# A change to a kernel

A Trainium2 kernel in Tile. Each change is traced through the code before it is run; then its result is given, and at the end why.

## The inputs

The reference program's inputs, by name, type and shape:

~~~text
x: float32 [8, 2048, 256]
adj: int32 [2048, 2048]
L0_gnn_Wq: float32 [256, 256]
L0_gnn_bq: float32 [256]
L0_gnn_Wk: float32 [256, 256]
L0_gnn_bk: float32 [256]
L0_gnn_Wv: float32 [256, 256]
L0_gnn_bv: float32 [256]
L0_gnn_Wo: float32 [256, 256]
L0_gnn_bo: float32 [256]
L0_gnn_gamma: float32 [256]
L0_gnn_beta: float32 [256]
L1_gnn_W: float32 [256, 256]
L1_gnn_a: float32 [128]
~~~

## The kernel

This version passes the check below. Parts that the changes do not touch are left out, as marked.

~~~python
from contextlib import ExitStack
import concourse.bass as bass
import concourse.tile as tile
from concourse import mybir
from concourse.masks import make_identity
from concourse._compat import with_exitstack
F32 = mybir.dt.float32
BF16 = mybir.dt.bfloat16
I32 = mybir.dt.int32
FP8 = mybir.dt.float8e5
AF = mybir.ActivationFunctionType
ALU = mybir.AluOpType
PSUM = bass.MemoryType.PSUM
P = 128
EPS = 1e-5
GONE = -float(2**53)
NEG_MAX = -3.0e38
EDGE = 80.0
FULL = 57344.0
def bcast(ap, axis, n):
    ap = ap.unsqueeze(axis)
    shape = list(ap.shape)
    shape[axis] = n
    return ap.broadcast_to(shape)
def mean_rstd(nc, small, mv, n, tag):
    rstd = small.tile([P, n], F32, tag=tag, name=tag)
    nc.vector.tensor_scalar(rstd, mv[:, :, 1], EPS, None, ALU.add)
    nc.scalar.activation(rstd, rstd, AF.Sqrt)
    nc.vector.reciprocal(rstd, rstd)
    return rstd
def row_stats(nc, small, mv, row):
    st = small.tile([P, 6], F32, tag="st", name="st")
    nc.vector.bn_stats(st, row)
    nc.vector.bn_aggr(mv, st)
# ... lines 35 to 37 left out
):
    nc = tc.nc
    B, N, F = x.shape
    H = 4
    DH = F // H
    QB = 512
    HALF = 2 * QB
    NQB = N // QB
    NKT = N // P
    NCH = N // 256
    NT = QB // P
    FC = F // P
    const = ctx.enter_context(tc.tile_pool(name="const_l", bufs=1))
    big = ctx.enter_context(tc.tile_pool(name="big", bufs=2))
    small = ctx.enter_context(tc.tile_pool(name="small", bufs=2))
    ctx.enter_context(tc.manual_schedule())
    first_layer = ctx.enter_context(ExitStack())
    weights_of = first_layer.enter_context(tc.tile_pool(name="first_e", bufs=10))
    psum = first_layer.enter_context(tc.tile_pool(name="first_psum", bufs=1, space=PSUM))
    rest = []
    def pair(dtype=F32):
        n = QB if dtype == F32 else 2 * QB
        return psum.tile([P, 2, n], dtype, tag="big", name="big", bufs=3)
    def banks(name):
        return [psum.tile([P, QB], F32, tag=f"both{k}", name=name) for k in range(2)]
    def aux(dtype=F32):
        return rest[0][:, 1, :] if rest else pair(dtype)[:, 0, :]
    def heads_tile(name, tag, bufs=2):
        return big.tile([P, 2, QB], F32, tag=tag, name=name, bufs=bufs)
    def load(rows, blk, queue=nc.sync):
        xb = big.tile([P, NT, F], F32, tag="x", name="x", bufs=3)
        queue.dma_start(xb, rows[blk * QB : (blk + 1) * QB, :].rearrange("(t p) f -> p t f", p=P))
        return xb
    def ahead(rows, queue):
        coming = load(rows, 0, queue)
        for blk in range(NQB):
            xb = coming
            if blk + 1 < NQB:
                coming = load(rows, blk + 1, queue)
            yield xb
    power = const.tile([P, 1], F32, tag="power", name="power")
    nc.vector.memset(power, -0.5)
    def norms():
        rstd = small.tile([P, NKT], F32, tag="rstd", name="rstd", bufs=3)
        off = small.tile([P, NKT], F32, tag="off", name="off", bufs=3)
        return rstd, off
    def roots(mv, rstd, off, of):
        nc.gpsimd.tensor_scalar(rstd[:, of], mv[:, of, 1], EPS, None, ALU.add)
        nc.gpsimd.tensor_tensor(rstd[:, of], rstd[:, of], power.broadcast_to([P, of.stop - of.start]), ALU.pow)
        nc.gpsimd.tensor_scalar(off[:, of], mv[:, of, 0], -1.0, None, ALU.mult)
        nc.gpsimd.tensor_tensor(off[:, of], off[:, of], rstd[:, of], ALU.mult)
    def normal(xb, blk, two, norm):
        rstd, off = norm
        hs = []
        for t in (2 * two, 2 * two + 1):
            n = blk * NT + t
            h = big.tile([P, F], F32, tag="h", name="h", bufs=3)
            nc.scalar.activation(
                h, xb[:, t, :], AF.Relu, scale=rstd[:, n : n + 1], bias=off[:, n : n + 1]
            )
            hs.append(h)
        return hs
    def narrow(to, lhsT, rhs, start, stop):
        for j in range(0, P, 32):
            nc.tensor.matmul(to[j : j + 32], lhsT[:, j : j + 32], rhs, start=start, stop=stop)
    def flip(to, tile):
        nc.tensor.transpose(to, tile, ident)
    def turn(hs, two, hT):
        ps = aux().rearrange("p (t c r) -> p c t r", t=2, c=FC)
        for u in range(2):
            for c in range(FC):
                flip(ps[:, c, u, :], hs[u][:, c * P : (c + 1) * P])
        nc.scalar.copy(
            hT[:, :, two * 256 : (two + 1) * 256].rearrange("p c (t r) -> p c t r", t=2), ps
        )
    def block_turned(xb, blk, norm, hT):
        hs = normal(xb, blk, 0, norm)
        yield True
        turn(hs, 0, hT)
        hs = normal(xb, blk, 1, norm)
        yield
        turn(hs, 1, hT)
        yield
# ... lines 121 to 133 left out
    aside = []
    quiet = []
    here = [-3]
    def later(k=1):
        n = here[0]
        while here[0] < n + k:
            yield False
    def tick():
        moved = False
        for steps_of in list(quiet):
            got = next(steps_of, quiet)
            if got is quiet:
                quiet.remove(steps_of)
            moved = moved or got is not False
        return moved
    def advance(all_of=True, mask_first=False):
        moved = all_of and tick()
        for steps_of in sorted(aside, key=lambda steps_of: mask_first and steps_of is not all_limits):
            got = next(steps_of, aside)
            if got is aside:
                aside.remove(steps_of)
            moved = moved or got is not False
            if got is None:
                if here[0] < 0:
                    aside.append(aside.pop(aside.index(steps_of)))
                break
        return moved
    def drain(until=lambda: False):
        while not until() and advance():
            pass
    limit = const.tile([P, NQB, NKT, QB], FP8, tag="limit", name="limit")
    below = const.tile([P, NQB, 2 * NT], I32, tag="below", name="below")
    made = []
    identb = const.tile([P, P], BF16, tag="identb", name="identb")
    nc.vector.tensor_copy(identb, ident)
    ones = const.tile([P, 32], F32, tag="ones", name="ones")
    nc.vector.memset(ones, 1.0)
    adj_in = [big.tile([P, 1024], I32, tag="kv", name="adj_in", bufs=12) for _ in range(3)]
    masks = big.tile([P, 2, 1024], BF16, tag="kv", name="masks", bufs=12)
    def limits():
        parts = [(qb, t, half) for qb in range(NQB) for t in range(NT) for half in range(2)]
        def fetch(k):
            qb, t, half = parts[k]
            q0 = qb * QB + t * P
            raw = adj_in[k % 3]
            nc.sync.dma_start(raw, adj[q0 : q0 + P, half * 1024 : (half + 1) * 1024])
            return raw
        def cast(k):
            m = masks[:, k % 2, :]
            nc.scalar.copy(m, raws[k])
            qb, t, half = parts[k]
            nc.vector.tensor_reduce(
                below[:, qb, 2 * t + half : 2 * t + half + 1], raws[k], mybir.AxisListType.X, ALU.min
            )
            return m
# ... lines 189 to 192 left out
        for k, (qb, t, half) in enumerate(parts):
# ... lines 194 to 198 left out
            nc.vector.tensor_scalar(
                limit[:, qb, half * 8 : (half + 1) * 8, t * P : (t + 1) * P],
                ps, 0.0, 0.5, ALU.not_equal, ALU.subtract, saturate=False,
            )
            if k + 1 < len(parts):
                m = cast(k + 1)
            if (t, half) == (NT - 1, 1):
                made.append(qb)
            yield
            while here[0] < 0 and made:
                yield False
    qkv, norm_of = {}, {}
    TURN = (1, NCH - 2, 2 * NCH - 2, 3 * NCH + 1)
    def first_of(b):
        return (b - 1) * NQB * NCH
    def block(b, blk, xb, turned, qs, ks, vs):
        def due(*slots):
            return b == 0 or here[0] >= first_of(b) + slots[blk]
        while not due(*TURN):
            yield False
        hT = big.tile([P, FC, QB], F32, tag="hT", name="hT", bufs=1)
        yield from block_turned(xb, blk, norm_of[b], hT)
        turned.append(blk)
        while b == 1 and len(made) < NQB:
            yield False
        for name in ("qkv" if blk == 2 else "kvq"):
            while not due(*{
                "k": (0, 0, 3 * NCH - 1, 3 * NCH + 1),
                "v": (0, 0, 3 * NCH + 1, 3 * NCH + 3),
# ... lines 228 to 230 left out
            if name == "v":
                r = big.tile([P, NT, F], F32, tag="kv", name="v", bufs=12)
                for two in range(NT // 2):
                    nc.scalar.copy(r[:, 2 * two : 2 * two + 2, :], sides(wT["v"], two, hT))
                    if two == 1:
                        vs.append(r)
                    yield
                continue
            if name == "q":
                r = big.tile([P, FC, QB], F32, tag="q", name="qT", bufs=4)
            else:
                r = big.tile([P, FC, QB], F32, tag="kv", name="kT", bufs=12)
            for oc in range(FC):
# ... lines 244 to 252 left out
                nc.scalar.activation(
                    r[:, oc, :], ps, AF.Identity, bias=bcol[name][:, oc : oc + 1], scale=PART[name]
                )
                if oc == FC - 1:
                    (qs if name == "q" else ks).append(r)
                yield
    def batch(b):
        qkv[b] = ([], [], [])
        rstd, off = norm_of[b] = norms()
        mv = small.tile([P, NKT, 2], F32, tag="mv", name="mv", bufs=1)
        ready, turned = [], []
        def slot():
            n = here[0]
            while b and here[0] < n + 1:
                yield False
        def statistics():
            for blk in range(NQB):
                while (
                    here[0] < first_of(b) + TURN[blk] - 2 or len(turned) < blk
                    if b
                    else blk > len(turned) + 1
                ):
                    yield False
# ... lines 276 to 281 left out
                yield from slot()
                ready.append(xb)
        quiet.append(statistics())
        for blk in range(NQB):
            while len(ready) <= blk:
                yield False
            yield from block(b, blk, ready[blk], turned, *qkv[b])
    first_batch, all_limits = batch(0), limits()
    next(first_batch)
    for _ in range(2):
        next(quiet[0])
    PART = {"q": 0.5 / EDGE, "k": 1.0}
    wT = {}
    for name, w in (("q", Wq), ("k", Wk), ("v", Wv), ("o", Wo)):
        raw = big.tile([P, FC, F], F32, tag="c", name="w_raw")
# ... lines 297 to 299 left out
        if name == "o":
            got = big.tile([P, FC, F], F32, tag="c", name="w_halves")
# ... lines 302 to 307 left out
        wT[name] = const.tile([P, FC, F], F32, tag=f"w{name}", name=f"w{name}")
        for ic in range(FC):
            ps = aux()[:, :F]
            for oc in range(FC):
                nc.tensor.transpose(
                    ps[:, oc * P : (oc + 1) * P], raw[:, oc, ic * P : (ic + 1) * P], ident
                )
            nc.scalar.copy(wT[name][:, ic, :], ps)
    bcol = {}
    for name, v in (("q", bq), ("k", bk)):
        bcol[name] = const.tile([P, FC], F32, tag=f"b{name}", name=f"b{name}")
# ... lines 319 to 321 left out
    for name, v in (("o", bo), ("gamma", gamma), ("beta", beta)):
        brow[name] = const.tile([P, F], F32, tag=f"r{name}", name=f"r{name}")
        nc.sync.dma_start(brow[name], v.partition_broadcast(P))
    bv_col = small.tile([P, 2], F32, tag="bv", name="bv", bufs=1)
# ... lines 326 to 329 left out
    spread_bv = big.tile([P, 2, P], F32, tag="h", name="spread_bv", bufs=3)
    nc.vector.tensor_copy(spread_bv, bcast(bv_col, 2, P))
    def bias():
        ps = aux()[:, :F]
        for s in range(2):
            nc.tensor.matmul(
                ps, spread_bv[:, s, :], wT["o"][:, s, :], start=(s == 0), stop=(s == 1)
            )
        nc.vector.scalar_tensor_tensor(brow["o"], ps, float(NCH), brow["o"], ALU.mult, ALU.add)
        yield
    def scores(qb, kt, hp, qs, ks):
# ... lines 341 to 350 left out
        e = weights_of.tile([P, 2, QB], F32, tag="E", name="E")
# ... lines 352 to 355 left out
    def exponential(e):
        nc.scalar.activation(e, e, AF.Exp, scale=0.25 * EDGE)
    def weigh(kt, part, es, vs, both, first):
        for h in range(H):
            mine = slice(h * DH + 32 * part, h * DH + 32 * part + 32)
            nc.tensor.matmul(
                both[part][32 * h : 32 * h + 32, :],
                vs[kt // NT][:, kt % NT, mine],
                es[h // 2][:, h % 2, :],
                start=first,
                stop=not first,
            )
    def add_up(es, sums):
        for h in range(H):
            nc.tensor.matmul(
                sums[32 * h : 32 * h + 32, :], ones, es[h // 2][:, h % 2, :], start=True, stop=True
            )
    def divide(sums):
        s = big.tile([P, QB], F32, tag="s", name="s", bufs=1)
        nc.scalar.copy(s, sums)
        got = small.tile([P, 16], F32, tag="sum", name="sum")
        nc.sync.dma_start(got, s[0:P:32, :].rearrange("h (j i) -> h j i", i=16))
        return got
    def spread(got):
        nc.vector.reciprocal(got, got)
        held = dram.tile([H, QB], F32, tag="inv", name="inv", bufs=3)
        nc.sync.dma_start(held.rearrange("h (j i) -> (h j) i", i=16), got)
        r = big.tile([P, QB], F32, tag="r", name="r", bufs=1)
        for h in range(H):
            nc.sync.dma_start(r[32 * h : 32 * h + 32, :], held[h, :].partition_broadcast(32))
        return r
    def accumulate(acc, both, r, first):
        to = acc if first else heads_tile("c", "c")
        for part in range(2):
            nc.vector.tensor_tensor(to[:, part, :], both[part], r, ALU.mult)
        if not first:
            nc.gpsimd.tensor_tensor(acc, acc, to, ALU.add)
    def finish(b, qb, acc):
        rstd, off = norm_of[b]
# ... lines 395 to 399 left out
        o = big.tile([P, NT, F], F32, tag="o", name="o")
        for t in range(NT):
            i = qb * NT + t
            nc.scalar.activation(
                o[:, t, :], xb[:, t, :], AF.Relu, scale=rstd[:, i : i + 1], bias=off[:, i : i + 1]
            )
        nc.gpsimd.tensor_tensor(o, o, bcast(brow["o"], 1, NT), ALU.add)
        yield True
        while here[0] < n + 3:
            yield False
        mv = small.tile([P, NT, 2], F32, tag="mv2", name="mv2")
        for two in range(NT // 2):
            ps = aux().rearrange("p (t f) -> p t f", t=2)
            for u in range(2):
                t = 2 * two + u
                for part in range(2):
                    narrow(
                        ps[:, u, :],
                        acc[:, part, t * P : (t + 1) * P],
                        wT["o"][:, part, :],
                        start=(part == 0),
                        stop=(part == 1),
                    )
            mine = o[:, 2 * two : 2 * two + 2, :]
            nc.vector.tensor_tensor(mine, mine, ps, ALU.add)
        yield
        for t in range(NT):
            row_stats(nc, small, mv[:, t, :], o[:, t, :])
        rstd2 = small.tile([P, NT], F32, tag="rstd2", name="rstd2")
        off2 = small.tile([P, NT], F32, tag="off2", name="off2")
        roots(mv, rstd2, off2, slice(0, NT))
        yield from later()
        for t in range(NT):
            nc.scalar.activation(
                o[:, t, :], o[:, t, :], AF.Identity,
                scale=rstd2[:, t : t + 1], bias=off2[:, t : t + 1],
            )
        for k in range(3):
            if k == 1:
                xb = load(x[b], qb)
            yield from later()
            more = (bcast(brow["gamma"], 1, NT), bcast(brow["beta"], 1, NT), xb)[k]
            nc.gpsimd.tensor_tensor(o, o, more, ALU.add if k else ALU.mult)
        nc.gpsimd.dma_start(
            x1[b][qb * QB : (qb + 1) * QB, :].rearrange("(t p) f -> p t f", p=P), o
        )
        yield from later()
        for t in range(NT):
            row_stats(nc, small, moments[:, b, qb * NT + t, :], o[:, t, :])
        yield True
    shared, following, near = {}, {}, []
    moments = const.tile([P, B, NKT, 2], F32, tag="moments", name="moments")
    least = const.tile([P, B, H], F32, tag="least", name="least")
    spans = const.tile([P, B, 2 * H], F32, tag="spans", name="spans")
    def sources_of(W, a):
        w = const.tile([P, FC, F], F32, tag="wq", name="w")
        nc.sync.dma_start(w, W.rearrange("(c p) f -> p c f", p=P))
        a_sb = big.tile([P, 4, DH], F32, tag="h", name="a", bufs=3)[:, :2, :]
        nc.sync.dma_start(a_sb, a.rearrange("(s d) -> s d", s=2).partition_broadcast(P))
        yield True
        wa = const.tile([P, FC, 32], F32, tag="wa", name="wa")
        nc.gpsimd.memset(wa, 0.0)
        for ic in range(FC):
            for s in range(2):
                prod = big.tile([P, H, DH], F32, tag="h", name="prod", bufs=3)
                nc.gpsimd.tensor_tensor(
                    prod, w[:, ic, :].rearrange("p (h d) -> p h d", h=H), bcast(a_sb[:, s, :], 1, H), ALU.mult
                )
                yield from later(2)
                nc.vector.tensor_reduce(
                    wa[:, ic, H * s : H * s + H], prod, mybir.AxisListType.X, ALU.add
                )
        shared["w"], shared["wa"] = w, wa
    def sources(held, h, **place):
        es = []
        for half in range(2):
            e = big.tile([P, HALF], F32, name="es", **place)
            nc.sync.dma_start(
                e,
                held[h, 2 * half : 2 * half + 2, :, :]
                .rearrange("b c p -> (b c p)")
                .partition_broadcast(P),
            )
            es.append(e)
        return es
    def preparation(b):
        w, wa = shared["w"], shared["wa"]
        rstd, off = norms()
        roots(moments[:, b], rstd, off, slice(0, NKT))
        norm = rstd, off
        yield True
        er = const.tile([P, NQB, P], F32, tag="wv", name="er")
        hTs = []
        for blk, xb in enumerate(ahead(x1[b], nc.sync if b else nc.gpsimd)):
            if blk == 0:
                yield from later(0 if b else 2)
                yield True
            hT = big.tile([P, FC, QB], F32, tag="kv", name="hT1", bufs=12)
            yield from block_turned(xb, blk, norm, hT)
            ps = aux()[:, :P]
            for ic in range(FC):
                for c in range(NT):
# ... lines 502 to 507 left out
                    )
            nc.scalar.copy(er[:, blk, :], ps)
            hTs.append(hT)
            yield
        ends = small.tile([P, 2], F32, tag="ends", name="ends")
        nc.vector.tensor_reduce(ends[:, 0:1], er, mybir.AxisListType.XY, ALU.max)
        nc.vector.tensor_reduce(ends[:, 1:2], er, mybir.AxisListType.XY, ALU.min)
        held = dram.tile([2 * H, NQB, NT, P], F32, tag=f"er{b}", name=f"er{b}")
        for c in range(NT):
            nc.sync.dma_start(held[:, :, c, :], er[32 * c : 32 * c + 2 * H, :, :])
        bounds = dram.tile([P, 2], F32, tag=f"ends{b}", name=f"ends{b}")
        nc.sync.dma_start(bounds, ends)
        yield from later()
        gm = big.tile([P, P, 2], F32, tag="h", name="gm", bufs=3)
# ... lines 522 to 524 left out
        for _ in range(3):
            yield True
        top = small.tile([P, 2 * H], F32, tag="top", name="top")
        low = small.tile([P, 2 * H], F32, tag="bottom", name="bottom")
        each = gm.rearrange("p (c k) s -> p s k c", k=32)
        nc.vector.tensor_reduce(top, each[:, 0, : 2 * H, :], mybir.AxisListType.X, ALU.max)
        nc.vector.tensor_reduce(low, each[:, 1, : 2 * H, :], mybir.AxisListType.X, ALU.min)
        off_s = small.tile([P, H], F32, tag="off_s", name="off_s")
        nc.scalar.activation(off_s, top[:, :H], AF.Copy, scale=-0.8)
        off_d = small.tile([P, H], F32, tag="off_d", name="off_d")
        nc.scalar.activation(off_d, top[:, H:], AF.Copy, scale=-1.0)
        nc.gpsimd.tensor_tensor(spans[:, b, :], top, low, ALU.subtract)
        nc.gpsimd.tensor_tensor(least[:, b, :], top[:, :H], low[:, H:], ALU.add)
        yield True
        ps = aux().rearrange("p (b k) -> p b k", k=P)
        for blk in range(NQB):
            flip(ps[:, blk, :], er[:, blk, :])
        ed = ps.rearrange("p b (c k) -> p (b c) k", k=32)[:, :, H : 2 * H]
        far = small.tile([P, NKT, H], F32, tag="far", name="far")
        nc.vector.scalar_tensor_tensor(far, ed, -0.8, bcast(off_s, 1, NKT), ALU.mult, ALU.add)
        logs = small.tile([P, NKT // 2, 2, H], F32, tag="logs", name="logs", bufs=1)
        nc.vector.tensor_tensor(
            logs.rearrange("p n s h -> p (n s) h"), ed, bcast(off_d, 1, NKT), ALU.add
        )
        yield
        quot = small.tile([P, NKT // 2, H], F32, tag="quot", name="quot")
        nc.gpsimd.tensor_tensor(quot, logs[:, :, 0, :], logs[:, :, 1, :], ALU.subtract)
        nc.scalar.activation(far, far, AF.Exp)
        share = small.tile([P, NKT // 2, 2, H], F32, tag="share", name="share")
        nc.scalar.activation(share, logs, AF.Exp)
        yield True
        nc.scalar.activation(quot, quot, AF.Exp)
        yield True
        if b == 0:
            following[0] = sources(held, 0, tag="q", bufs=4)
        while b == 0 and here[0] < (B - 1) * NQB * NCH + 3 * NCH + 4:
            yield False
        qn = []
        flat = share.rearrange("p n s h -> p (n s) h")
        for blk in range(NQB):
            q = big.tile([P, NT, F], F32, tag="kv", name="qn", bufs=12)
            for two in range(2):
                ps = sides(w, two, hTs[blk])
                n = blk * NT + 2 * two
                nc.vector.tensor_tensor(
                    q[:, 2 * two : 2 * two + 2, :].rearrange("p t (h d) -> p (t h) d", h=H),
                    ps.rearrange("p t (h d) -> p (t h) d", h=H),
                    bcast(flat[:, n : n + 2, :].rearrange("p t h -> p (t h)"), 2, DH),
                    ALU.mult,
                )
                if two == 1:
                    qn.append(q)
                if blk == NQB - 1 and two == 1:
                    shared[b] = qn, held, off_s, far, quot, flat
                yield
    def fill(qb):
        while here[0] < (B - 1) * NQB * NCH + qb * NCH + NCH - 1:
            yield False
        for two in range(NKT // 2):
            mine = limit[:, qb, 2 * two : 2 * two + 2, :]
            nc.scalar.activation(mine, mine, AF.Relu, scale=2.0 * FULL, saturate=False)
            yield True
    def last_batch():
        yield from batch(B - 1)
        yield from sources_of(W, a)
        yield from preparation(0)
    steps = [(b, qb, c) for b in range(B) for qb in range(NQB) for c in range(NCH)]
    aside += [first_batch, all_limits]
    for _ in range(6):
        advance()
    aside.append(bias())
    accs = {}
    def prepared(step):
        b, qb, c = step
        drain(lambda: qb in made and b in qkv and len(qkv[b][1]) > c // 2 and len(qkv[b][0]) > qb)
        qs, ks, _ = qkv[b]
        tiles = [[scores(qb, 2 * c + k, hp, qs, ks) for hp in range(2)] for k in range(2)]
# ... lines 602 to 607 left out
        for hp in range(2):
            both = heads_tile("add", "add")
            nc.gpsimd.tensor_tensor(both, tiles[0][hp], tiles[1][hp], ALU.add)
            added.append(both)
        yield added
    weights = {}
    for n in range(-2, len(steps)):
        here[0] = n
        if n >= 0:
            b, qb, c = steps[n]
            if n == 0:
                aside.sort(key=lambda steps_of: steps_of is all_limits)
            b1 = 1 if n == 1 else b + 2 if (qb, c) == (NQB - 1, NCH - 2) else B
            if b1 < B:
                aside.append(batch(b1) if b1 + 1 < B else last_batch())
            if b == B - 1 and c == NCH - 2:
                aside.append(fill(qb))
            drain(lambda: len(qkv[b][2]) > c // 2)
            both = banks("both")
            def contexts(k):
                for part in range(2):
                    weigh(2 * c + k, part, weights[n][0][k], qkv[b][2], both, k == 0)
            contexts(0)
        if n < NQB * NCH or qb == NQB - 1 or qb == 0 and c < NCH // 2:
            advance(n < 0)
        coming = prepared(steps[n + 2]) if n + 2 < len(steps) else iter(())
        weights[n + 2] = [next(coming, None)]
        inside = -1 <= n < len(steps) - 1
        if inside:
            sums = pair()[:, 0, :]
            add_up(weights[n + 1][1], sums)
            got = divide(sums)
        weights[n + 2].append(next(coming, None))
        if n >= 0:
            contexts(1)
            if c == 0:
                accs[qb] = heads_tile("acc", "acc")
            accumulate(accs[qb], both, r, c == 0)
            weights.pop(n)
            if c == NCH - 1:
                quiet.append(finish(b, qb, accs[qb]))
        if inside:
            r = spread(got)
        advance(mask_first=0 <= n < NCH)
    inverse_most = const.tile([P, 4 * B], F32, tag="most", name="most")
    def nears(near, es, h, off_s):
        for half in range(2):
            nc.scalar.activation(
                near[:, 2 * half : 2 * half + 2, :].rearrange("p b q -> p (b q)"),
                es[half], AF.Exp, scale=0.8, bias=off_s[:, h : h + 1],
            )
    def clipped(jt, h, near, far, edge):
        e = second_e.tile([P, NQB, QB], F32, tag="e", name="e")
        for of in (slice(0, 2), slice(2, 4)) if edge else (slice(0, 4),):
            nc.vector.scalar_tensor_tensor(
                e[:, of, :], near[:, of, :], far[:, jt, h : h + 1], limit[:, of, jt, :],
                ALU.max, ALU.min,
            )
        return e
    def weigh_rows(jt, h, e, qn, acc):
        for part in range(2):
            own = slice(h * DH + 32 * part, h * DH + 32 * part + 32)
            for blk in range(NQB):
                nc.tensor.matmul(
                    acc[part][32 * blk : 32 * blk + 32, :],
                    qn[jt // NT][:, jt % NT, own],
                    e[:, blk, :],
                    start=(jt == 0),
                    stop=(jt == NKT - 1),
                )
    def add_up_rows(jt, blocks, for_sums, den, first, last):
        for blk in range(NQB):
            nc.tensor.matmul(
                den[32 * blk : 32 * blk + 32, :],
                for_sums[:, jt, :],
                blocks[blk],
                start=first,
                stop=last,
            )
    def column(to, h):
        return to[:, h * DH : (h + 1) * DH].rearrange("(n p) d -> p n d", p=P)
    def ending(k, cT, dT):
        b, h = passes[k]
        xs = big.tile([P, NKT, DH], F32, tag="acc", name="xh")
        nc.sync.dma_start(xs, column(x1[b], h))
        yield True
        ps = aux().rearrange("p (c k) -> p c k", c=NT)
        for c in range(NT):
            flip(ps[:, c, :], dT[:, c * P : (c + 1) * P])
        r = small.tile([P, NT, NQB], F32, tag="inverse", name="inverse")
        nc.vector.reciprocal(r, ps.rearrange("p c (b k) -> p c b k", k=32)[:, :, :, 0])
        nc.vector.tensor_reduce(
            inverse_most[:, k : k + 1], r.rearrange("p c b -> p (c b)"), mybir.AxisListType.X, ALU.max
        )
        yield
        z = big.tile([P, NQB, NT, DH], F32, tag="c", name="z")
        for part in range(2):
            ps = aux().rearrange("p (t f) -> p t f", t=NT)
            for t in range(NT):
                flip(ps[:, t, :], cT[:, part, t * P : (t + 1) * P])
            nc.vector.tensor_tensor(
                z[:, :, :, 32 * part : 32 * part + 32].rearrange("p b t d -> p t b d"),
                ps.rearrange("p t (b d) -> p t b d", d=32),
                bcast(r, 3, 32),
                ALU.mult,
            )
            yield
        low = big.tile([P, NQB, NT, DH], F32, tag="c", name="low")
        for half in range(2):
            of = slice(2 * half, 2 * half + 2)
            xh = xs[:, half * (NKT // 2) : (half + 1) * (NKT // 2), :].rearrange("p n d -> p (n d)")
            zh, lh = (i[:, of, :, :].rearrange("p b t d -> p (b t d)") for i in (z, low))
            nc.scalar.activation(lh, zh, AF.Relu, scale=-1.0)
            nc.scalar.activation(lh, lh, AF.Exp, scale=-1.0)
            nc.scalar.activation(zh, zh, AF.Relu)
            nc.scalar.activation(xh, xh, AF.Copy, bias=-1.0)
            yield True
            nc.gpsimd.tensor_tensor(zh, zh, lh, ALU.add)
            nc.gpsimd.tensor_tensor(xh, xh, zh, ALU.add)
            yield True
        nc.sync.dma_start(column(out[b], h), xs)
    LAG = 2
    SINGLE = (3, NKT // 2 - 1)
    first_layer.close()
    second_e = ctx.enter_context(tc.tile_pool(name="second_e", bufs=5))
    psum = ctx.enter_context(tc.tile_pool(name="second_psum", bufs=1, space=PSUM))
    near = psum.tile([P, NQB, QB], F32, tag="near", name="near")
    rest.append(psum.tile([P, 2, QB], F32, tag="rest", name="rest"))
    passes = [(b, h) for b in range(B) for h in range(H)]
    rounds = [(k, jt) for k in range(len(passes)) for jt in range(NKT)]
    drain(lambda: 0 in shared)
    def begun(k, jt):
        b, h = passes[k]
        if jt == 0:
            nears(near, following.pop(k), h, shared[b][2])
        return clipped(jt, h, near, shared[b][3], jt in (0, NKT - 1))
    ready = [begun(*rounds[0]), begun(*rounds[1])]
    due, ts, acc, den, before = [], None, None, None, None
    for s, (k, jt) in enumerate(rounds):
        here[0] = len(steps) + s // 4
        b, h = passes[k]
        qn, held, off_s, far, quot, share = shared[b]
        if s + 2 < len(rounds):
            ready.append(begun(*rounds[s + 2]))
        now = ready.pop(0)
        if jt == 0:
            acc = banks("acc1")
            for_sums = big.tile([P, NKT, 32], F32, tag="sr"[k % 2], name="for_sums", bufs=1)
            nc.scalar.copy(for_sums, bcast(share[:, :, h], 2, 32))
            if h == 0 and b + 1 < B:
                aside.append(preparation(b + 1))
        if jt == (2 if k % 4 < 3 else 8) and k + 1 < len(passes):
            b1, h1 = passes[k + 1]
            drain(lambda: b1 in shared)
            following[k + 1] = sources(shared[b1][1], h1, tag="add")
        weigh_rows(jt, h, now, qn, acc)
        m = jt // 2
        if m in SINGLE:
            due.append((s, jt, [now[:, blk, :] for blk in range(NQB)]))
        elif jt % 2 == 0:
            ts = []
            for half in range(2):
                t = heads_tile("t", "q", 4)
                nc.scalar.activation(
                    t, now[:, 2 * half : 2 * half + 2, :], AF.Copy, scale=quot[:, m, h : h + 1]
                )
                ts.append(t)
        else:
            for half in range(2):
                nc.gpsimd.tensor_tensor(
                    ts[half], ts[half], now[:, 2 * half : 2 * half + 2, :], ALU.add
                )
            due.append((s + LAG, jt, [ts[blk // 2][:, blk % 2, :] for blk in range(NQB)]))
        if jt == NKT - 1:
            cT = big.tile([P, 2, QB], F32, tag="hT", name="cT", bufs=1)
            for part in range(2):
                nc.scalar.copy(cT[:, part, :], acc[part])
        for entry in [entry for entry in due if entry[0] <= s]:
            due.remove(entry)
            _, j, blocks = entry
            if j == 1:
                den = rest[0][:, 0, :]
            add_up_rows(j, blocks, for_sums, den, j == 1, j == NKT - 1)
        if jt == NKT - 1:
            dT = const.tile([P, QB], F32, tag="wk", name="dT")
            nc.scalar.copy(dT, den)
            aside.insert(0, ending(k, cT, dT))
        if jt != NKT - 3:
            advance()
    drain()
    bad = small.tile([P, 4], F32, tag="bad", name="bad", bufs=1)
    worst = small.tile([P, 4], F32, tag="worst", name="worst", bufs=1)
    nc.vector.tensor_reduce(worst[:, 0:1], spans, mybir.AxisListType.XY, ALU.max)
    nc.vector.tensor_reduce(worst[:, 1:2], least, mybir.AxisListType.XY, ALU.min)
    nc.vector.tensor_reduce(worst[:, 2:3], inverse_most, mybir.AxisListType.X, ALU.max)
    lowest = small.tile([P, 1], I32, tag="lowest", name="lowest", bufs=1)
    nc.vector.tensor_reduce(lowest, below, mybir.AxisListType.XY, ALU.min)
    nc.vector.tensor_copy(worst[:, 3:4], lowest)
    for k, (bound, op) in enumerate(
        ((60.0, ALU.is_gt), (-12.0, ALU.is_lt), (1e26, ALU.is_gt), (0.0, ALU.is_lt))
    ):
        nc.vector.tensor_scalar(bad[:, k : k + 1], worst[:, k : k + 1], bound, None, op)
    ps = aux()
    nc.tensor.matmul(ps[:1, :4], ones[:, 0:1], bad, start=True, stop=True)
    total = small.tile([1, 1], F32, tag="total", name="total", bufs=1)
    nc.vector.tensor_reduce(total, ps[:1, :4], mybir.AxisListType.X, ALU.add)
    nc.vector.tensor_scalar(verdict, total, 0.0, None, ALU.is_gt)
@with_exitstack
def gat_layer(ctx, tc, x1, adj, W, a, out, ident):
    nc = tc.nc
    B, N, F = out.shape
    H = 4
    D = F // H
    BLK = 512
    NB = N // BLK
    NT = BLK // P
    NI = N // P
    FC = F // P
    const = ctx.enter_context(tc.tile_pool(name="a_const", bufs=1))
    rows = ctx.enter_context(tc.tile_pool(name="a_rows", bufs=5))
    wide = ctx.enter_context(tc.tile_pool(name="a_wide", bufs=3))
    work = ctx.enter_context(tc.tile_pool(name="a_work", bufs=2))
    small = ctx.enter_context(tc.tile_pool(name="a_small", bufs=4))
    ps_big = ctx.enter_context(tc.tile_pool(name="a_ps_big", bufs=2, space=PSUM))
    ps_pj = ctx.enter_context(tc.tile_pool(name="a_ps_pj", bufs=1, space=PSUM))
    ps_o = ctx.enter_context(tc.tile_pool(name="a_ps_o", bufs=2, space=PSUM))
    def load_x(b, blk):
        xb = rows.tile([P, NT, F], F32, tag="x", name="x")
        nc.sync.dma_start(
            xb, x1[b][blk * BLK : (blk + 1) * BLK, :].rearrange("(t p) f -> p t f", p=P)
        )
        return xb
    first = [load_x(0, blk) for blk in range(NB)]
    w_sb = const.tile([P, FC, F], F32, tag="w", name="w")
    nc.sync.dma_start(w_sb, W.rearrange("(c p) f -> p c f", p=P))
    a_src = const.tile([P, 2], F32, tag="a_src", name="a_src")
    nc.vector.memset(a_src, 0.0)
    a_col = const.tile([P, 1], F32, tag="a_col", name="a_col")
# ... lines 846 to 849 left out
    a_dst = const.tile([P, P], F32, tag="a_dst", name="a_dst")
    nc.vector.tensor_copy(a_dst, a_col.broadcast_to([P, P]))
    mask = []
    for i in range(NI):
        raw = wide.tile([P, N], I32, tag="wide", name="adj_in")
        nc.sync.dma_start(raw, adj[i * P : (i + 1) * P, :])
        m = const.tile([P, N], BF16, tag=f"mask{i}", name=f"mask{i}")
        nc.vector.tensor_scalar(m, raw, 0.0, GONE, ALU.is_le, ALU.mult)
        mask.append(m)
    def pj():
        return ps_pj.tile([P, 1024], F32, tag="pj", name="pj")
    def project(xb):
        mv = small.tile([P, NT, 2], F32, tag="mv", name="mv", bufs=2)
# ... lines 863 to 866 left out
        for t in range(NT):
            h = work.tile([P, F], F32, tag="h", name="h")
            nc.vector.tensor_scalar(h, xb[:, t, :], mv[:, t, 0:1], 0.0, ALU.subtract, ALU.max)
            nc.scalar.activation(h, h, AF.Copy, scale=rstd[:, t : t + 1])
            for c in range(FC):
                nc.tensor.transpose(
                    ps[:, c, t * P : (t + 1) * P], h[:, c * P : (c + 1) * P], ident
                )
        hT = work.tile([P, FC, BLK], F32, tag="hT", name="hT", bufs=1)
        nc.scalar.copy(hT, ps)
        ps = pj().rearrange("p (t f) -> p t f", t=NT)
        for t in range(NT):
# ... lines 879 to 886 left out
        qn = rows.tile([P, NT, F], F32, tag="qn", name="qn", bufs=7)
        nc.vector.tensor_copy(qn, ps)
        ps = pj().rearrange("p (c f) -> p c f", c=2)
        for oc in range(FC):
# ... lines 891 to 898 left out
        qT = rows.tile([P, FC, BLK], F32, tag="qT", name="qT", bufs=4)
        nc.scalar.copy(qT, ps)
        ps = pj()[:, : NT * H].rearrange("p (t h) -> p t h", h=H)
        for t in range(NT):
# ... lines 903 to 910 left out
        es = small.tile([P, NT, H], F32, tag="es", name="es", bufs=8)
        nc.vector.tensor_scalar(es, ps, 0.8, None, ALU.mult)
        return xb, qn, qT, es
    def destinations(h, blocks):
        own = slice((h % 2) * D, (h % 2 + 1) * D)
        ed = work.tile([P, N], F32, tag="ed", name="ed")
        ed02 = work.tile([P, N], F32, tag="ed02", name="ed02")
        for two in range(NB // 2):
            ps = pj()
            for k in range(2):
                nc.tensor.matmul(
                    ps[:, k * BLK : (k + 1) * BLK],
                    a_dst[own, :],
                    blocks[2 * two + k][2][own, h // 2, :],
                    start=True,
                    stop=True,
                )
            cols = slice(two * 1024, (two + 1) * 1024)
            nc.vector.tensor_copy(ed[:, cols], ps)
            nc.scalar.activation(ed02[:, cols], ps, AF.Copy, scale=0.2)
        return ed, ed02
    def attend(h, i, ed, ed02, blocks):
        es = blocks[i // NT][3]
        e = wide.tile([P, N], F32, tag="wide", name="e")
        nc.vector.scalar_tensor_tensor(
            e, ed, es[:, i % NT, h : h + 1], ed02, ALU.add, ALU.max
        )
        top = small.tile([P, 1], F32, tag="top", name="top")
        nc.vector.tensor_tensor_reduce(
            e, e, mask[i], 1.0, NEG_MAX, ALU.add, ALU.max, top
        )
        nc.vector.tensor_scalar(top, top, -1.0, None, ALU.mult)
        return e, top
    def exponentials(e, top):
        den = small.tile([P, 1], F32, tag="den", name="den")
        nc.scalar.activation(e, e, AF.Exp, bias=top, accum_out=den)
        return den
    def turn(e):
        eT = []
        for half in range(2):
            ps = ps_big.tile([P, 8, P], F32, tag="eT", name="eT_ps")
            for k in range(8):
                j = half * 8 + k
                nc.tensor.transpose(ps[:, k, :], e[:, j * P : (j + 1) * P], ident)
            t = wide.tile([P, 8, P], F32, tag="eT", name="eT")
            nc.scalar.copy(t, ps)
            eT.append(t)
        return eT
    def weigh(h, eT, blocks):
        ps = ps_o.tile([P, D], F32, tag="o", name="o_ps")
        for j in range(NI):
            nc.tensor.matmul(
                ps,
                eT[j // 8][:, j % 8, :],
                blocks[j // NT][1][:, j % NT, h * D : (h + 1) * D],
                start=(j == 0),
                stop=(j == NI - 1),
            )
        return ps
    def finish(b, h, i, ps, den, blocks):
        r = small.tile([P, 1], F32, tag="r", name="r")
        nc.vector.reciprocal(r, den)
        lo = small.tile([P, D], F32, tag="lo", name="lo", bufs=2)
        hi = small.tile([P, D], F32, tag="hi", name="hi", bufs=2)
        nc.vector.tensor_scalar(lo, ps, r, 0.0, ALU.mult, ALU.min)
        nc.vector.tensor_scalar(hi, ps, r, 0.0, ALU.mult, ALU.max)
        nc.scalar.activation(lo, lo, AF.Exp)
        nc.gpsimd.tensor_scalar(lo, lo, -1.0, None, ALU.add)
        nc.gpsimd.tensor_tensor(hi, hi, lo, ALU.add)
        xb = blocks[i // NT][0]
        mine = xb[:, i % NT, h * D : (h + 1) * D]
        nc.gpsimd.tensor_tensor(mine, mine, hi, ALU.add)
        if h == H - 1 and i % NT == NT - 1:
            blk = i // NT
            nc.gpsimd.dma_start(
                out[b, blk * BLK : (blk + 1) * BLK, :].rearrange("(t p) f -> p t f", p=P), xb
            )
    blocks = [project(xb) for xb in first]
    steps = [(h, i) for h in range(H) for i in range(NI)]
    last = len(steps) - 1
    for b in range(B):
        eds = {0: destinations(0, blocks)}
        e, top = attend(*steps[0], *eds[0], blocks)
        den = exponentials(e, top)
        weighed = None
        following = []
        for n, (h, i) in enumerate(steps):
            if n < last:
                h1, i1 = steps[n + 1]
                e1, top1 = attend(h1, i1, *eds[h1], blocks)
            eT = turn(e)
            if n < last:
                den1 = exponentials(e1, top1)
            if n:
                finish(b, *steps[n - 1], *weighed, blocks)
            weighed = weigh(h, eT, blocks), den
            if i == NI // 2 and h + 1 < H:
                eds[h + 1] = destinations(h + 1, blocks)
            if h == H - 1 and i in (5, 9, 13) and b + 1 < B:
                following.append(project(load_x(b + 1, len(following))))
            e, den = e1, den1
        finish(b, *steps[last], *weighed, blocks)
        if b + 1 < B:
            following.append(project(load_x(b + 1, len(following))))
        blocks = following
@with_exitstack
def adj_preln_kernel(
# ... lines 1018 to 1020 left out
):
    nc = tc.nc
    B, N, F = x.shape
    const = ctx.enter_context(tc.tile_pool(name="const", bufs=1))
    dram = ctx.enter_context(tc.tile_pool(name="dram", bufs=1, space=bass.MemoryType.DRAM))
    ident = const.tile([P, P], F32, tag="ident", name="ident")
    make_identity(nc, ident)
    x1 = [dram.tile([N, F], F32, tag=f"x1_{b}", name=f"x1_{b}") for b in range(B)]
    verdict = const.tile([1, 1], I32, tag="verdict", name="verdict")
# ... lines 1030 to 1032 left out
    with tc.If(nc.values_load(verdict, min_val=0, max_val=1) != 0):
        gat_layer(tc, x1, adj, W, a, out, ident)
_INS = [
# ... lines 1036 to 1038 left out
_OUTS = [((8, 2048, 256), "float32")]
def kernel(**inputs):
# ... lines 1041 to 1047 left out
    for name in _INS:
        v = _np.ascontiguousarray(inputs[name])
        arrays[f"in_{name}_dram"] = v
        args.append(
            nc.dram_tensor(
# ... lines 1053 to 1055 left out
    for i, (shape, dtype) in enumerate(_OUTS):
        dt = _mybir.dt.from_np(_np.dtype(dtype))
        args.append(nc.dram_tensor(f"out_{i}_dram", shape, dt, kind="ExternalOutput").ap())
# ... lines 1059 to 1064 left out
~~~

## The check

Each version is built for the chip and then run in the instruction-level simulator with its race detector on. The run must end, and the outputs must be finite and agree with the reference within bounds. A version can fail by a data race, a semaphore race, a deadlock, NaN or inf, wrong values, a read of memory that it has not written, or a refusal by the build. The simulator fills memory that was never written with NaN and refuses most reads of bytes that still belong to an earlier tile. Tile gives a tile its slot at its first write; tiles of one tag take their slots in the order in which the code first writes them, while other ready work may be reordered; a deadlock over slots is found when the kernel is built. The race detector takes semaphore waits and drains, with what follows from them, as order. Queue order serves between TensorE's matmuls and transposes, except in the row-tile case below; on another engine it does not order a compute instruction's write after an earlier compute instruction's read, whatever the distance. It also counts as data races, when nothing orders them, two engines on one PSUM bank and 32-partition quadrant, reads included; two matmuls from different row tiles of one tiling mode into one bank and quadrant; and two Pool instructions in which different Q7 cores both read or both write the same 16 partitions, the cores being counted from each operand's start partition. A wait on an engine's compute instruction covers its earlier compute instructions. Most reads of SBUF or PSUM bytes last written under another tensor's name are refused, padding included.

## Change 1, to the kernel above

~~~diff
--- before.py
+++ after.py
@@ -447,6 +447,8 @@
         for t in range(NT):
             row_stats(nc, small, moments[:, b, qb * NT + t, :], o[:, t, :])
         yield True
+    SINGLE = (2, NKT // 2 - 1)
+    FOURS = ((0, 1), (3, 4), (5, 6))
     shared, following, near = {}, {}, []
     moments = const.tile([P, B, NKT, 2], F32, tag="moments", name="moments")
     least = const.tile([P, B, H], F32, tag="least", name="least")
@@ -549,11 +551,15 @@
         yield
         quot = small.tile([P, NKT // 2, H], F32, tag="quot", name="quot")
         nc.gpsimd.tensor_tensor(quot, logs[:, :, 0, :], logs[:, :, 1, :], ALU.subtract)
+        quads = quot[:, SINGLE[0], :], quot[:, SINGLE[1], :], low[:, :H]
+        for to, (first, second) in zip(quads, FOURS):
+            nc.gpsimd.tensor_tensor(to, logs[:, first, 1, :], logs[:, second, 1, :], ALU.subtract)
         nc.scalar.activation(far, far, AF.Exp)
         share = small.tile([P, NKT // 2, 2, H], F32, tag="share", name="share")
         nc.scalar.activation(share, logs, AF.Exp)
         yield True
         nc.scalar.activation(quot, quot, AF.Exp)
+        nc.scalar.activation(quads[2], quads[2], AF.Exp)
         yield True
         if b == 0:
             following[0] = sources(held, 0, tag="q", bufs=4)
@@ -575,7 +581,7 @@
                 if two == 1:
                     qn.append(q)
                 if blk == NQB - 1 and two == 1:
-                    shared[b] = qn, held, off_s, far, quot, flat
+                    shared[b] = qn, held, off_s, far, (quot, quads), flat
                 yield
     def fill(qb):
         while here[0] < (B - 1) * NQB * NCH + qb * NCH + NCH - 1:
@@ -727,7 +733,6 @@
             yield True
         nc.sync.dma_start(column(out[b], h), xs)
     LAG = 2
-    SINGLE = (3, NKT // 2 - 1)
     first_layer.close()
     second_e = ctx.enter_context(tc.tile_pool(name="second_e", bufs=5))
     psum = ctx.enter_context(tc.tile_pool(name="second_psum", bufs=1, space=PSUM))
@@ -741,19 +746,38 @@
         if jt == 0:
             nears(near, following.pop(k), h, shared[b][2])
         return clipped(jt, h, near, shared[b][3], jt in (0, NKT - 1))
+    due, open_of = [], {}
+    def sum_up(until):
+        for entry in sorted((entry for entry in due if entry[0] <= until), key=lambda entry: entry[0]):
+            due.remove(entry)
+            _, k, j, blocks = entry
+            state = open_of[k]
+            add_up_rows(
+                j, blocks, state["for_sums"], rest[0][:, 0, :], state["left"] == state["all"], state["left"] == 1
+            )
+            state["left"] -= 1
+            if state["left"] == 0:
+                dT = const.tile([P, QB], F32, tag="wk", name="dT")
+                nc.scalar.copy(dT, rest[0][:, 0, :])
+                aside.insert(0, ending(k, state["cT"], dT))
     ready = [begun(*rounds[0]), begun(*rounds[1])]
-    due, ts, acc, den, before = [], None, None, None, None
+    acc, ts, pairs_of = None, None, {}
     for s, (k, jt) in enumerate(rounds):
         here[0] = len(steps) + s // 4
         b, h = passes[k]
-        qn, held, off_s, far, quot, share = shared[b]
+        qn, held, off_s, far, (quot, quads), share = shared[b]
         if s + 2 < len(rounds):
             ready.append(begun(*rounds[s + 2]))
         now = ready.pop(0)
+        fours = FOURS[: 0 if k == 0 else 2 if k == len(passes) - 1 else 3]
+        tail_of = {second: first for first, second in fours}
+        heads = tuple(first for first, _ in fours)
         if jt == 0:
             acc = banks("acc1")
             for_sums = big.tile([P, NKT, 32], F32, tag="sr"[k % 2], name="for_sums", bufs=1)
             nc.scalar.copy(for_sums, bcast(share[:, :, h], 2, 32))
+            n = NKT // 2 + len(SINGLE) - len(fours)
+            open_of[k] = {"for_sums": for_sums, "left": n, "all": n}
             if h == 0 and b + 1 < B:
                 aside.append(preparation(b + 1))
         if jt == (2 if k % 4 < 3 else 8) and k + 1 < len(passes):
@@ -763,37 +787,38 @@
         weigh_rows(jt, h, now, qn, acc)
         m = jt // 2
         if m in SINGLE:
-            due.append((s, jt, [now[:, blk, :] for blk in range(NQB)]))
+            due.append((s, k, jt, [now[:, blk, :] for blk in range(NQB)]))
         elif jt % 2 == 0:
             ts = []
             for half in range(2):
-                t = heads_tile("t", "q", 4)
+                t = heads_tile("t", "o", 2) if k and m in (3, 6) else heads_tile("t", "q", 4)
                 nc.scalar.activation(
                     t, now[:, 2 * half : 2 * half + 2, :], AF.Copy, scale=quot[:, m, h : h + 1]
                 )
                 ts.append(t)
         else:
+            if m in tail_of:
+                for t in pairs_of[tail_of[m]]:
+                    nc.scalar.activation(t, t, AF.Copy, scale=quads[heads.index(m - 1)][:, h : h + 1])
             for half in range(2):
                 nc.gpsimd.tensor_tensor(
                     ts[half], ts[half], now[:, 2 * half : 2 * half + 2, :], ALU.add
                 )
-            due.append((s + LAG, jt, [ts[blk // 2][:, blk % 2, :] for blk in range(NQB)]))
+                if m in tail_of:
+                    nc.gpsimd.dma_start(ts[half], pairs_of[tail_of[m]][half], accum_op=ALU.add)
+            pairs_of[m] = ts
+            if m not in heads:
+                wait = LAG + 3 if m in tail_of else LAG
+                due.append((s + wait, k, jt, [ts[blk // 2][:, blk % 2, :] for blk in range(NQB)]))
         if jt == NKT - 1:
             cT = big.tile([P, 2, QB], F32, tag="hT", name="cT", bufs=1)
             for part in range(2):
                 nc.scalar.copy(cT[:, part, :], acc[part])
-        for entry in [entry for entry in due if entry[0] <= s]:
-            due.remove(entry)
-            _, j, blocks = entry
-            if j == 1:
-                den = rest[0][:, 0, :]
-            add_up_rows(j, blocks, for_sums, den, j == 1, j == NKT - 1)
-        if jt == NKT - 1:
-            dT = const.tile([P, QB], F32, tag="wk", name="dT")
-            nc.scalar.copy(dT, den)
-            aside.insert(0, ending(k, cT, dT))
+            open_of[k]["cT"] = cT
+        sum_up(s)
         if jt != NKT - 3:
             advance()
+    sum_up(len(rounds) + LAG + 3)
     drain()
     bad = small.tile([P, 4], F32, tag="bad", name="bad", bufs=1)
     worst = small.tile([P, 4], F32, tag="worst", name="worst", bufs=1)
~~~

### Trace

1. Hunks in order.
- `SINGLE` moves up and becomes `(2, 7)`. `FOURS` is new.
- `preparation`: three Pool subtractions into `quot[:, 2]`, `quot[:, 7]` and `low[:, :H]`, one more Exp on `quads[2]`, and a changed `shared[b]` tuple.
- `sum_up` and `open_of` replace the inline sum loop. They touch `rest[0][:, 0, :]`, `dT` (tag "wk"), `cT` (tag "hT") and `for_sums` (tags "s", "r").
- Round loop: tiles of m = 3 and m = 6 take tag "o" with 2 slots when k > 0. Head pairs are rescaled on ScalarE and added to the tail pair by a Pool-issued accumulating DMA. The tail's sum is due 5 rounds later.
- A last `sum_up` comes before `drain()`.

2. Algebra of a four. A pair holds `even*exp(log0-log1) + odd`, to be weighted with the share at jt = 2m+1. The head is scaled by `exp(logs[first,1]-logs[second,1])` and added to the tail, which is weighted at the tail's odd jt. `heads.index(m - 1)` for m = 1, 4, 6 gives 0, 1, 2, which matches `quads`. Entries 2 and 7 of `quot` get their Exp with the whole tile, and `quads[2]` gets its own. Since m = 2 and 7 are SINGLE, `quot[:, m]` is never read there as a pair factor. The values agree.

3. Does `low` lose data? `spans` and `least` read it before the Pool write, and Tile orders read before write. Tag "bottom" has 2 slots. Preparation(b+2) starts in pass (b+1, 0), after the last use of batch b's factors. Closed.

4. Counts. Singles are jt 4, 5, 14, 15. There are 6 pairs, so 10 entries for k = 0. With three fours 7 remain, and with two fours in the last pass 8 remain. `n = 8 + 2 - len(fours)` gives 10, 7, 8. `start` and `stop` fall on the first and last entry.

5. Do two passes overlap in bank 0 of `rest`? Tail m = 6 has jt 13 and is due at 13 + 5 = 18, which is jt 2 of the next pass. That next pass's first entry is the single at jt 4. In pass 0 all ends at jt 15. The groups do not interleave, so the has_written clearing that the Trainium skill's PSUM page describes does no harm. `for_sums` alternates between tags "s" and "r", so pass k's tile is not overwritten before jt 2 of pass k+1.

6. `ending(k)` now starts at jt 2 of pass k+1. It reads `dT` on its second step and `cT` by its fourth, well before the next `cT` at jt 15 and the next `dT`. Closed.

7. The accumulating DMA is fp32 to fp32, SBUF to SBUF, issued from Pool. The Trainium skill's DMA page ties accumulate to SWDGE, which this is. It also warns that nothing holds the destination bytes between the read and the write. Here the earlier writer is the Pool add and the later reader is the matmul, and Tile tracks both through `ts[half]`. No second DMA targets those bytes. Closed.

8. Tag "q", 4 slots, k > 0. m = 0 takes two at jt 0 and is read last by the DMA at jt 3. m = 1 takes two at jt 2 and is read at jt 8. m = 4 at jt 8 takes m = 0's slots. m = 5 at jt 10 takes m = 1's, since `sum_up` at jt 8 has used them. By the next pass's m = 0, m = 4's have been read at jt 14 and m = 5's at jt 13. It fits.

9. Tag "o" by itself: m = 3 holds both slots from jt 6 to the DMA at jt 9. m = 6 holds both from jt 12 to jt 2 of the next pass. Steady state fits with exactly 2 slots and nothing spare.

10. Who else holds "o"? `finish` writes `o = big.tile([P, NT, F], ..., tag="o")` from the same pool (2 slots by default). The last `finish` (b = 7, qb = 3) joins `quiet` at the last step L = len(steps) - 1. In the second layer `here[0] = len(steps) + s // 4 = L + 1 + s // 4`. The lines that set its `n` are left out (part of `finish`). Its use in `here[0] < n + 3` needs a fixed value to get past in the first layer, and the generator cannot have started before L, so n is at least L.

11. Earliest schedule of that `finish`:
- n + 3 = L + 3 is reached at s = 8: the matmuls and the add into `o`.
- s = 9: row stats, roots, then `later()`.
- s = 12 (here = L + 4): the Identity activations.
- s = 16: multiply by gamma, and the reload of `xb`.
- s = 20: add beta.
- s = 24 (here = L + 7): add `xb`, then the DMA to `x1`.
- s = 28 (here = L + 8): `row_stats(... o[:, t, :])`, the last read of `o`.

`drain` does not change `here`, so none of these come sooner. The new top-level `n = NKT // 2 + ...` would matter only if `finish` read the outer `n`. In that case its wait would chase the loop variable in the first layer, so that reading does not hold.

12. Pass 1 covers s = 16 to 31. At s = 22 (k = 1, jt = 6, m = 3) the condition `if k and m in (3, 6)` holds and two "o" tiles are first written by ScalarE. The last `finish` still has one slot, so half 0 gets the other and half 1 needs the slot of `o`.

13. Can `o` be released? Its remaining accesses are the Pool add and Pool DMA written at s = 24, and the VectorE stats at s = 28. The kernel is under `tc.manual_schedule()`, read here as keeping written order. ScalarE then stops at the half 1 activation of s = 22. At s = 23 Pool's `tensor_tensor(ts[1], ts[1], now...)` waits for that activation, and the Pool add into `o` stands behind it. The activation waits for `o`'s release, which waits for that Pool add: a cycle. The guard `if k` keeps only pass 0 away from "o", but the last `finish` reaches to s = 28, inside pass 1.

14. Could reordering open the cycle? The accesses to `o` do not depend on `t`, so a scheduler free to pull them forward could. A manual schedule speaks against that, and this is the main doubt.

15. Remaining places. No tag grows: an "o" tile is 4 KiB either way. `quads` are `[P, 1]` scale slices, legal on ScalarE. The final `sum_up` finds nothing due, because the last pass ends at jt 15.

16. Weighing: arithmetic, PSUM groups and the DMA all close. The one open fault is three tiles for two "o" slots at s = 22, on every run of the written order. The forecast is a deadlock over slots, found at build.

Verdict before the run: it deadlocks (chance of passing: 17 in 100).

### Result

The version deadlocked.

~~~text
DeadlockException: Deadlock detected!
Tile t_25129 (needed by I-25130, InstActivation from kernel.py::795) is waiting for a slot of tag 'o' of pool 'big' (bufs=2); all of that tag's slots are held by o_24576, t_25127.
Tile e_25178 (needed by I-25179, InstTensorScalarPtr from kernel.py::668) is waiting for a slot of tag 'e' (without tag= or offset=, a tile's tag is its name) of pool 'second_e' (bufs=5); all of that tag's slots are held by e_25068, e_25090, e_25117, e_25143, e_25156.
Tile es_25396 (needed by I-25397, InstDMACopy from kernel.py::479) is waiting for a slot of tag 'add' of pool 'big' (bufs=2); all of that tag's slots are held by es_25017, es_25019.
If the tiles on a line above must be live at the same time, raise bufs= for their tag or give some of them another tag.
  line 1084, in kernel: with _tile.TileContext(nc) as tc:
~~~

## Trying a fix

Steps 12 and 13 found it: at s = 22 the ScalarE write of `t_25129` needs an 'o' slot, while `o_24576` and `t_25127` hold both. The 'e' and 'add' lines follow from that stall. Pass 1 must stay off "o" and, with only four "q" slots, skip the fours.

~~~diff
--- before.py
+++ after.py
@@ -770,5 +770,5 @@
             ready.append(begun(*rounds[s + 2]))
         now = ready.pop(0)
-        fours = FOURS[: 0 if k == 0 else 2 if k == len(passes) - 1 else 3]
+        fours = FOURS[: 0 if k < 2 else 2 if k == len(passes) - 1 else 3]
         tail_of = {second: first for first, second in fours}
         heads = tuple(first for first, _ in fours)
@@ -792,5 +792,5 @@
             ts = []
             for half in range(2):
-                t = heads_tile("t", "o", 2) if k and m in (3, 6) else heads_tile("t", "q", 4)
+                t = heads_tile("t", "o", 2) if k > 1 and m in (3, 6) else heads_tile("t", "q", 4)
                 nc.scalar.activation(
                     t, now[:, 2 * half : 2 * half + 2, :], AF.Copy, scale=quot[:, m, h : h + 1]
~~~

Pass 1 now runs like pass 0: its pairs take "q", are summed two rounds later, and all 10 entries end at jt 15. The first "o" pair comes at s = 38, after the last `row_stats` on `o` at about s = 28. From pass 2 the slot counts of steps 8 and 9 hold. What remains is a fault the build had not reached, such as a race around the accumulating DMA or values beyond the bounds. Chance of passing: 80 in 100.

The patched version passed the check.

The run passed; it was not a run on a chip. The patch cures the fault: when pass 2 first borrows tag `o`, the last `finish` is done with it. Pass 1 gives up its three fours and makes 10 sums instead of 7. The "must" of the try is too strong: more slots for tag `o`, as the message suggests, or for tag `q` could also serve, if space allows. The forecast's s = 28 rests on a left-out `n`.

## Why change 1 failed

The rule comes from the message: tag `o` of pool `big` has two slots, and a third live tile waits; when the release of every held slot itself waits for that tile, the build finds a deadlock.

Before the change the round loop drew its pair tiles from tag `q` alone, so the last `finish` could hold its `o` into pass 1 without harm.

On a chip. The build stops while the instructions are being ordered, so no program exists and nothing reaches a chip.

The trace in hindsight. The forecast was right. Step 12 decided it, with steps 10, 11 and 13 behind it. One statement is too wide. Step 6: "`ending(k)` now starts at jt 2 of pass k+1"; with no fours, pass 0 ends its sums at s = 15, and the last pass has only two fours and also ends at its own jt 15. In the patched version pass 1 ends at its jt 15 too. Steps 10 and 11 rested on the left-out `n` of `finish`. Step 14's doubt is settled: no reordering freed the slot. The trace named no second fault, and the run of the patched version showed none.

To carry over. When a change lets a new loop borrow an old tag, find the last use of that tag's tiles by every generator still holding one, in the borrowing loop's own step count, and compare it with the first borrowed write in each early pass. Where the slots run out, the write only waits, unless the release of every held slot itself waits for that write: then it is a deadlock.
